# A change to a kernel

A Trainium2 kernel in raw Bass for eight cores. Each change is traced through the code before it is run; then its result is given, and at the end why.

## The inputs

From the reference program:

~~~python
kernel_name = 'mk_macaron_d1_jaxref_r8_21c69f'
_drawn_inputs = setup_inputs
def setup_inputs(seed: int=0):
    np.random.seed(seed)
    _w = jnp.asarray
    def _L0_attn_setup():
        import jax, jax.numpy as jnp
        import numpy as np
        HIDDEN = 256
        HEADS = 16
        HEAD_DIM = HIDDEN // HEADS
        key = jax.random.key(seed)
        kx, kq, kk, kv, ko = jax.random.split(key, 5)
        s = 1.0 / np.sqrt(HIDDEN)
        return {'x': jax.random.normal(kx, (2, 256, HIDDEN), dtype=jnp.float32), 'Wq': jax.random.normal(kq, (HIDDEN, HIDDEN), dtype=jnp.float32) * s, 'Wk': jax.random.normal(kk, (HIDDEN, HIDDEN), dtype=jnp.float32) * s, 'Wv': jax.random.normal(kv, (HIDDEN, HIDDEN), dtype=jnp.float32) * s, 'Wo': jax.random.normal(ko, (HIDDEN, HIDDEN), dtype=jnp.float32) * s}
    _L0_attn_in = _L0_attn_setup()
    def _L0_ffn_setup():
        import jax, jax.numpy as jnp
        import numpy as np
        HID = 256
        INTER = 1024
        NEXP = 8
        TOPK = 2
        EPS = 1e-05
        def _mock_fused_moe(x, selected_experts, routing_weights, expert_weight):
            y = jnp.einsum('bsh,hd->bsd', x, expert_weight)
            scale = routing_weights.sum(axis=-1, keepdims=True)
            return y * scale
        key = jax.random.key(seed)
        ks = jax.random.split(key, 6)
        s = lambda fan_in: 1.0 / np.sqrt(fan_in)
        return {'hidden_states': jax.random.normal(ks[0], (4, 512, HID), dtype=jnp.float32), 'gate_w': jax.random.uniform(ks[1], (HID, NEXP), jnp.float32, -s(HID), s(HID)), 'up_w': jax.random.uniform(ks[2], (HID, INTER), jnp.float32, -s(HID), s(HID)), 'down_w': jax.random.uniform(ks[3], (INTER, HID), jnp.float32, -s(INTER), s(INTER)), 'expert_weight': jax.random.normal(ks[4], (HID, HID), dtype=jnp.float32), 'ln_gamma': jnp.ones((HID,), jnp.float32), 'ln_beta': jnp.zeros((HID,), jnp.float32)}
    _L0_ffn_in = _L0_ffn_setup()
    _d = {'L0_attn_x': _L0_attn_in['x'], 'L0_attn_Wq': _L0_attn_in['Wq'], 'L0_attn_Wk': _L0_attn_in['Wk'], 'L0_attn_Wv': _L0_attn_in['Wv'], 'L0_attn_Wo': _L0_attn_in['Wo'], 'L0_ffn_gate_w': _L0_ffn_in['gate_w'], 'L0_ffn_up_w': _L0_ffn_in['up_w'], 'L0_ffn_down_w': _L0_ffn_in['down_w'], 'L0_ffn_expert_weight': _L0_ffn_in['expert_weight'], 'L0_ffn_ln_gamma': _L0_ffn_in['ln_gamma'], 'L0_ffn_ln_beta': _L0_ffn_in['ln_beta']}
    _x0 = _d['L0_attn_x']
    _d['L0_attn_x'] = jax.random.normal(jax.random.fold_in(jax.random.key(seed), 1), (1, 2048, 256), dtype=_x0.dtype)
    del _x0
    return _d
def setup_inputs(seed=0):
    import zlib
    import numpy as np
    out = dict(_drawn_inputs(seed))
    spreads = {'L0_ffn_ln_gamma': (1.0, 0.2), 'L0_ffn_ln_beta': (0.0, 0.1)}
    factors = {}
    for name, (base, spread) in spreads.items():
        noise = np.random.default_rng([zlib.crc32(name.encode()), seed]).standard_normal(out[name].shape)
        drawn = base * np.exp(spread * noise) if base else spread * noise
        out[name] = jnp.asarray(drawn.astype(out[name].dtype))
    for name, factor in factors.items():
        out[name] = (out[name] * factor).astype(out[name].dtype)
    return out
~~~

## The kernel

This version passes the check below. Parts that the changes do not touch are left out, as marked.

~~~python
from contextlib import ExitStack
from concourse import mybir
F32 = mybir.dt.float32
F32R = mybir.dt.float32r
BF16 = mybir.dt.bfloat16
ALU = mybir.AluOpType
ACT = mybir.ActivationFunctionType
AX = mybir.AxisListType
CORES = 8
P = 128
S = 2048
D = 256
I = 1024
E = 8
H = 16
DH = D // H
KC = D // P
IC = I // P
CH = 512
NC = S // CH
TC = CH // P
# ... lines 22 to 30 stand in the diff
PARTS = 6 * DH
NSH = 3
NPR = 4
EPS = 1e-5
LOWEST = -3.0e38
SCALE = float(DH) ** -0.5
KB = 1024
OWNC = NC
TURN_AFTER = 3
TURN_B = 5
T0_ALONE = 12
BEFORE_T1 = 4
# ... lines 43 to 57 stand in the diff
                    for j in range(G):
                        steps.append(("max", t, G * g + j, s))
# ... lines 60 to 65 left out
        for at, g in turns:
# ... lines 67 to 69 left out
    early, late = maxima(0), maxima(1)
    def feed(rows, n, kind):
        while n > 0 and rows:
            step, t, *what = rows.pop(0)
            if step != "pause":
                add((kind, *what) if step == "max" else (step, t, *what))
            n -= step in ("max", "pause")
# ... lines 77 to 94 stand in the diff
                add(("stack", c))
            add(("v", c, j))
            if upcoming and j == 1:
                statistics("a", upcoming)
        if upcoming:
            normal_rows("a", upcoming)
# ... lines 101 to 114 left out
    for c in range(NC):
        last = c == NC - 1
        for i in range(IC):
# ... lines 118 to 126 left out
            if c == 0 and i == IC - 1:
                statistics("a", c + 1)
# ... lines 129 to 138 stand in the diff
            if j:
                add(("norm", v - 1))
            if last:
                feed(early, 1, "max0")
# ... lines 143 to 165 left out
    for j in range(TC):
# ... lines 167 to 171 left out
        if j == 0:
            normal_rows("b", NC - 1)
        if j < 3:
            feed(early, 1, "max0m")
# ... lines 176 to 184 stand in the diff
    def score(n):
        nonlocal done
        for _ in range(n):
            if done < len(steps):
                add(("s", done))
            if done >= LAG:
                add(("pv", done - LAG))
                t, g, kt = steps[done - LAG]
                if kt == CORES * (t + 1) - 1:
                    add(("acc", t, g))
                elif kt == 1 and NG * t + g:
                    add(("accT", t - (g == 0), (g - 1) % NG))
                elif (t, g, kt) == (1, 0, 3):
                    add(("attT", 0))
                elif (t, g, kt) == (1, 0, 5):
                    add(("proj", 0))
            done += 1
    score(T0_ALONE)
    for _ in range((NG * CORES - T0_ALONE) // 2):
        score(2)
        feed(late, 1, "max1")
    feed(late, BEFORE_T1, "max1")
    for _ in range(NG * CORES):
        score(1)
        feed(late, 1, "max1")
        score(1)
    feed(late, len(late), "max1")
    score(LAG)
# ... lines 213 to 231 left out
ORDER, STEPS = make_order()
def numbered(*kinds):
    found = [e for e in ORDER if e[0] in kinds]
    return {e: n for n, e in enumerate(found)}
# ... lines 236 to 257 stand in the diff
        def tiny(name, shape, dt=F32):
            nonlocal small
            size = 4 if dt == F32 else 2
            for k in shape[1:]:
                size *= k
# ... lines 263 to 271 stand in the diff
        sd = tiny("sd", [P, TC])
        rs = tiny("rs", [P, TC])
        stat2 = tiny("stat2", [P, 6])
        mv2 = tiny("mv2", [P, 2, 2])
# ... lines 276 to 280 left out
        mxp = tiny("mxp", [P, OT, H, OT])
# ... lines 282 to 296 left out
        xT = [[at(f"xT{b}{k}", 56.0625 + 8 * b + 4 * k, [P, KC, CH], F32R) for k in range(2)] for b in range(2)]
# ... lines 298 to 305 left out
        wp = [[at(f"wp{m}{k}", 118.0625 + 4 * m + 2 * k, [P, KC, D], F32R) for k in range(2)] for m in range(3)]
# ... lines 307 to 310 left out
        raw_d = at("raw_d", 148.0625, [P, IC, D], F32)
        raw_g = at("raw_g", 156.0625, [P, KC, YW], F32)
        raw_w = at("raw_w", 158.1875, [P, 3, KC, D], F32)
        hT_own = [at(f"hT_own{k}", 140.0625 + 8 * k, [P, IC, OWN], F32R) for k in range(2)]
# ... lines 315 to 322 stand in the diff
        sums = at("sums", 204.5625, [P, G, P], F32)
        att = at("att", 201.0625, [P, D], F32)
        attT = at("attT", 203.5625, [P, KC, P], F32)
        ident16 = at("ident16", 206.5625, [P, P], BF16)
        mrow = at("mrow", 206.8125, [NSH * G, P], BF16)
        ones = at("ones", 204.5625, [P - PARTS, CH], BF16)
        K = K_early + K_late
        ps = ctx.enter_context(nc.psum_tensor("ps", [P, 8, CH], F32))
        k_parts_d = nc.dram_tensor("k_parts_d", (KC, 3, P, S), BF16).ap()
        q_parts_d = nc.dram_tensor("q_parts_d", (KC, 3, P, OWN), BF16).ap()
# ... lines 333 to 358 stand in the diff
        m_loaded = sem("m_loaded")
        acc_zeroed = sem("acc_zeroed")
        qk_done, exp_done, pv_done = (sem(n) for n in ("qk_done", "exp_done", "pv_done"))
        acc_out, acc_turned, att_ready, att_turned, attT_ready = (
# ... lines 363 to 369 stand in the diff
            return P * tiles_of(c)
        def hidden(c):
            return hT_own if c == OWNC else hT
        def diagonal(e):
            t, g, kt = STEPS[e]
            return kt >= CORES * t
        SPLIT_FFN = 3 + TC
        STACK = 16 * 3 * KC
        def shared_free(event):
            n = SHARED[event]
            if not n:
                return None
# ... lines 382 to 388 stand in the diff
            if kind == "accT":
                return att_ready, NG * what[0] + what[1] + 1
            if kind == "attT":
# ... lines 392 to 395 left out
        def bank_of(event):
            return 6 + MOE_RING[event] % 2 if event in MOE_RING else 2 + UP_RING[event] % 2
        def ring_free(ring, event):
            n = ring[event]
            if n < 2:
                return None
            kind, *what = next(e for e, m in ring.items() if m == n - 2)
            if kind == "up":
                return relu_done, IC * what[0] + what[1] + 1
            if kind == "k":
                return rest_done, KC * what[0] + what[1] + 1
            if kind in ("max0", "max0m"):
                return max0_free, MAX0[(kind, *what)] + 1
            if kind == "moe":
                return moe_scaled, what[0] + 1
            if kind == "s":
# ... lines 412 to 427 stand in the diff
                             up_w.rearrange("(c p) n -> p c n", p=P)[:, :, k * half:(k + 1) * half]).then_inc(loaded, 16)
# ... lines 429 to 440 stand in the diff
            def stack(dst, first, src, repeat, done):
                r = first
                for part in range(3):
                    n = 3 - part
                    if repeat:
                        rows = src[part:part + 1].broadcast_to([n, *src.shape[1:]])
                    else:
                        rows = src[0:n].rearrange("a (d h) s -> (a d) h s", h=H)
                    sp.dma_start(dst[r:r + n * DH // KC], rows).then_inc(done, 16)
                    r += n * DH // KC
            for event in ORDER:
# ... lines 452 to 465 stand in the diff
                        if c == 0:
                            sp.wait_ge(w_hi, SPLIT_FFN + 3)
                            sp.wait_ge(w_lo, SPLIT_FFN + 3)
                        if c >= 2:
                            sp.wait_ge(y_done, NT)
# ... lines 471 to 474 left out
                    sp.wait_ge(part_l, KC * c + w + 1)
                    chunk = k_parts_d[:, :, :, c * CH:(c + 1) * CH]
                    sp.dma_start(chunk[w].rearrange("a d s -> d a s"), parts[:, w]).then_inc(parts_stored[w], 16)
                elif kind == "stack":
                    c = what[0]
# ... lines 480 to 486 stand in the diff
                    for w in range(KC):
                        sp.dma_start(tile[w].rearrange("a d s -> d a s"), q_parts[:, :, w]).then_inc(q_parts_stored, 16)
                elif kind == "q_stack":
                    t = what[0]
                    tile = q_parts_d[:, :, :, t * P:(t + 1) * P]
                    sp.wait_ge(q_parts_stored, 16 * KC * (t + 1))
# ... lines 493 to 501 left out
            for j in range(OT):
                sp.wait_ge(x_done, NT + j + 1)
                sp.dma_start(out[j * P:(j + 1) * P, :], x_own[:, j, :]).then_inc(out_stored, 16)
            sp.wait_ge(out_stored, 16 * OT)
        @block.gpsimd
        def _(gp):
            count = [0]
            def link(ins):
                count[0] += 1
                ins.then_inc(pool, 1)
                gp.wait_ge(pool, count[0])
# ... lines 513 to 521 stand in the diff
                c, j = chunk_of(v)
                gp.wait_ge(gb_ready, 2)
                nc.gpsimd.tensor_tensor(x_tile(c, j), x_tile(c, j), bet[:], ALU.add).then_inc(x_beta, 1)
            for event in ORDER:
                kind, *what = event
                if kind == "up":
                    c, i = what
                    u = IC * c + i
                    gp.wait_ge(relu_done, u + 1)
                    if u >= 2:
                        gp.wait_ge(lo_done, u - 1)
                    r = relu[:, u % 2, 0:width(c)]
# ... lines 534 to 554 stand in the diff
                    t, g = what
                    n = NG * t + g
                    gp.wait_ge(top_ready, n + 1)
                    if n:
                        gp.wait_ge(top_turned, n)
# ... lines 560 to 565 left out
        def _(act):
            def weight_hi(dst, src, loaded, n):
                act.wait_ge(loaded, n)
                nc.scalar.copy(dst, src).then_inc(w_hi, 1)
            def square(c, u):
                act.wait_ge(relu_done, u + 1)
                if u % IC == 0 and c:
                    act.wait_ge(y_done, TC * c)
# ... lines 574 to 576 left out
                nc.scalar.activation(sd[:, 0:n], mv[:, 0:n, 1], ACT.Sqrt, bias=eps_t[:, 0:1]).then_inc(sd_ready, 1)
            def turned_hi(event):
# ... lines 579 to 586 stand in the diff
            for event in ORDER:
                kind, *what = event
# ... lines 589 to 631 left out
                elif kind == "k":
# ... lines 633 to 637 left out
                    nc.scalar.copy(parts[:, n % 2, 0], ps[:, bank_of(event), :]).then_inc(part_h, 1)
                elif kind == "k2":
                    n = KC * what[0] + what[1]
                    act.wait_ge(rest_done, n + 1)
                    nc.scalar.copy(parts[:, n % 2, 1], rest[:, n % 2]).then_inc(part_m, 1)
                elif kind == "v":
                    c, j = what
                    t = TC * c + j
                    act.wait_ge(vj_done, t + 1)
# ... lines 647 to 671 stand in the diff
                    if e >= NPR:
                        act.wait_ge(pv_done, e - NPR + 1)
                    nc.scalar.activation(pr[:, e % NPR, :, q0:P], ps[:, bank_of(event), :].rearrange("p (j q) -> p j q", j=G)[:, :, q0:P],
# ... lines 675 to 691 left out
        def _(v_):
# ... lines 693 to 697 left out
            def weight_lo(dst, src, hi, n):
                v_.wait_ge(w_hi, n)
                nc.vector.tensor_tensor(dst, src, hi.bitcast(F32), ALU.subtract).then_inc(w_lo, 1)
            stats_count = [0]
            def ln_stats(part, c, j):
                if part == "b":
                    v_.wait_ge(x_done, TC * c + j + 1)
                elif c == OWNC:
                    v_.wait_ge(x2_ready, j + 1)
                elif c == 0:
                    v_.wait_ge(tile_loaded[j], 16)
                else:
                    v_.wait_ge(x_loaded[c], 16)
                stats_count[0] += 1
                nc.vector.bn_stats(stat[:, j], x_tile(c, j)).then_inc(stats_done, 1)
            def ln_mean(part, c):
                v_.wait_ge(stats_done, stats_count[0])
                for j in range(tiles_of(c)):
                    last = nc.vector.bn_aggr(mv[:, j], stat[:, j])
                last.then_inc(mv_ready, 1)
            def ln_rows(part, c):
# ... lines 719 to 726 left out
                for j in range(n):
                    last = nc.vector.tensor_scalar(xn[:, j], x_tile(c, j), mv[:, j, 0:1], rs[:, j:j + 1], ALU.subtract, ALU.mult)
# ... lines 729 to 740 left out
            def masked_max(scores, first, w, dst):
                return nc.vector.tensor_tensor_reduce(scores, scores, mask[:, first:first + w], 1.0, LOWEST, ALU.add, ALU.max, dst)
            nc.vector.memset(eps_t[:], EPS).then_inc(eps_ready, 1)
            for event in ORDER:
# ... lines 745 to 765 left out
                elif kind == "up":
# ... lines 767 to 777 left out
                    if c == 0 and i == 3:
                        v_.wait_ge(gb_loaded, 32)
# ... lines 780 to 789 stand in the diff
                    k = v % 2
                    v_.wait_ge(moe_done, v + 1)
                    link(nc.vector.max(top8[:], ps[:, bank_of(event), D:YW]))
                    nc.vector.tensor_tensor(route[:, k:k + 1], top8[:, 0:1], top8[:, 1:2], ALU.add).then_inc(route_ready, 1)
                elif kind == "down":
# ... lines 795 to 798 left out
                    nc.vector.tensor_tensor(y[:, k], ps[:, 4 + Y_RING[event] % 2, 0:D], moe[:, k], ALU.add).then_inc(y_summed, 1)
# ... lines 800 to 807 left out
                elif kind == "norm":
# ... lines 809 to 815 left out
                    xt = x_tile(c, j)
                    nc.vector.scalar_tensor_tensor(xt, yh[:, k], rs2[:, k:k + 1], xt, ALU.mult, ALU.add).then_inc(x_done, 1)
                elif kind == "k":
                    n = KC * what[0] + what[1]
                    v_.wait_ge(part_h, n + 1)
# ... lines 821 to 827 stand in the diff
                        v_.wait_ge(q_part_l, t)
                    nc.vector.tensor_tensor(q_rest[:], ps[:, 0, 0:KC * P].rearrange("p (k n) -> p k n", k=KC), q_parts[:, 0],
                                            ALU.subtract).then_inc(q_rest_done, 1)
                elif kind in ("max0", "max0m"):
# ... lines 832 to 838 stand in the diff
                    n = MAX1[event]
                    v_.wait_ge(max1_full, n + 1)
                    b = 2 + 2 * (n % 2)
                    scores = ps[:, b:b + 2, :].rearrange("p a n -> p (a n)")
# ... lines 843 to 849 stand in the diff
                    last = [(n, e) for e, n in (MAX1 if t else MAX0).items() if e[1] == G * g + G - 1 and e[2] == 1][0]
                    v_.wait_ge(max1_free if t else max0_free, last[0] + 1)
                    nc.vector.tensor_reduce(mcol[:, t, G * g:G * g + G], mxp[:, t, G * g:G * g + G, :], AX.X, ALU.max).then_inc(top_ready, 1)
                elif kind == "mturn":
# ... lines 854 to 857 left out
                    nc.vector.tensor_copy(mrow[:], ps[0:NSH * G, 0, 0:P]).then_inc(mrow_ready, 1)
# ... lines 859 to 861 left out
                elif kind == "accT":
# ... lines 863 to 869 left out
                    nc.vector.tensor_tensor(att[:, G * DH * g:G * DH * (g + 1)].rearrange("p (j d) -> p j d", j=G), heads[:, :, 0:DH],
                                            inv[:].rearrange("p (j a) -> p j a", a=1).broadcast_to([P, G, DH]), ALU.mult).then_inc(att_ready, 1)
# ... lines 872 to 878 stand in the diff
            def wait(what):
                if what:
                    pe.wait_ge(*what)
            def turn(event):
# ... lines 883 to 885 left out
                if bank == 0:
                    wait(shared_free(event))
                elif TURN[event] > 1:
                    pe.wait_ge(xT_lo, TURN[event] - 1)
                for j in range(OT):
                    for k in range(KC):
                        mm = nc.tensor.transpose(ps[:, bank, k * OWN + P * j:k * OWN + P * j + P], xn[:, OT * h + j, P * k:P * k + P], ident[:])
                mm.then_inc(turned, 1)
            def product(dst, lhs, rhs, chunks):
                n = 0
                for k in chunks:
                    for a, b in ((0, 0), (0, 1), (1, 0)):
                        mm = nc.tensor.matmul(dst, lhs(a, k), rhs(b, k), start=(n == 0), stop=(n == 3 * len(chunks) - 1))
                        n += 1
                return mm
            def turned_rows(c):
                n = TURN[("turn", "a", c, tiles_of(c) // OT - 1)] + 1
                pe.wait_ge(xT_hi, n)
                pe.wait_ge(xT_lo, n)
            def normed_rows(c):
                n = TURN[("turn", "b", c, 1)] + 1
                pe.wait_ge(xT_hi, n)
                pe.wait_ge(xT_lo, n)
            pe.wait_ge(consts_ready, 1)
            for event in ORDER:
# ... lines 911 to 940 left out
                elif kind in ("down0", "down"):
# ... lines 942 to 947 left out
                    for i in range(IC // 2) if kind == "down0" else range(IC // 2, IC):
# ... lines 949 to 953 left out
                        for m, (a, b) in enumerate(((0, 0), (0, 1), (1, 0))):
                            mm = nc.tensor.matmul(ps[:, 4 + Y_RING[ring] % 2, 0:D], hid[a][:, i, P * j:P * j + P], wd[b][:, i, :],
# ... lines 956 to 958 left out
                elif kind == "k":
# ... lines 960 to 962 left out
                    if (c, w) == (0, 0):
                        pe.wait_ge(w_hi, SPLIT_FFN + 3)
                        pe.wait_ge(w_lo, SPLIT_FFN + 3)
                    wait(ring_free(UP_RING, event))
                    xt = xT[c % 2]
                    product(ps[:, bank_of(event), :], lambda a, k: wp[1][a][:, k, P * w:P * w + P], lambda b, k: xt[b][:, k, :],
                            range(KC)).then_inc(pj_done, 1)
                elif kind == "v":
                    c, j = what
                    wait(ring_free(Y_RING, event))
# ... lines 973 to 991 stand in the diff
                        pe.wait_ge(q_cleared, 1)
# ... lines 993 to 996 left out
                    wait(ring_free(ring_of(event), event))
                    nc.tensor.matmul(ps[:, bank_of(event), :], Q[:, 0, h, :], K[s][:, h, :], start=True, stop=True).then_inc(max0_full, 1)
                elif kind == "max1":
                    h, s = what
                    n = MAX1[event]
                    if n == 0:
                        pe.wait_ge(q_stacked[1], STACK)
# ... lines 1004 to 1010 stand in the diff
                            pe.wait_ge(ones_loaded[c], 16)
                    if n >= 2:
                        pe.wait_ge(max1_free, n - 1)
                    for c in range(2):
                        mm = nc.tensor.matmul(ps[:, 2 + 2 * (n % 2) + c, :], Q[:, 1, h, :], K[2 * s + c][:, h, :], start=True, stop=True)
                    mm.then_inc(max1_full, 1)
                elif kind == "mturn":
# ... lines 1018 to 1024 stand in the diff
                elif kind == "s":
                    e = what[0]
                    t, g, kt = STEPS[e]
                    if kt == 0:
                        pe.wait_ge(m_loaded, 16 * (NG * t + g + 1))
# ... lines 1030 to 1040 stand in the diff
                                              Q[:, t, h, q0:P], start=not diagonal(e), stop=True,
                                              skip_group_check=diagonal(e))
                    mm.then_inc(qk_done, 1)
# ... lines 1044 to 1050 stand in the diff
                    if kt == 0 and NG * t + g:
                        pe.wait_ge(acc_out, NG * t + g)
                    for j in range(G):
                        mm = nc.tensor.matmul(ps[32 * j:32 * j + DH + 1, 1, P * g + q0:P * g + P], V[:, kt, G * g + j, :], pr[:, e % NPR, j, q0:P],
                                              start=(kt == 0), stop=(kt == CORES * (t + 1) - 1))
                    mm.then_inc(pv_done, 1)
                elif kind == "accT":
                    t, g = what
                    pe.wait_ge(acc_out, NG * t + g + 1)
                    wait(shared_free(event))
                    nc.tensor.transpose(ps[:, 0, 0:P], sums[:, g], ident[:]).then_inc(acc_turned, 1)
                elif kind == "attT":
# ... lines 1063 to 1065 left out
                    for k in range(KC):
                        mm = nc.tensor.transpose(ps[:, 0, P * k:P * k + P], att[:, P * k:P * k + P], ident[:])
                    mm.then_inc(att_turned, 1)
                elif kind == "proj":
# ... lines 1070 to 1073 left out
                    for k in range(KC):
                        mm = nc.tensor.matmul(ps[:, 0, 0:D], attT[:, k, :], wo[:, k, :], start=(k == 0), stop=(k == KC - 1))
                    mm.then_inc(proj_done, 1)
def kernel(L0_attn_x, L0_attn_Wq, L0_attn_Wk, L0_attn_Wv, L0_attn_Wo, L0_ffn_gate_w, L0_ffn_up_w, L0_ffn_down_w,
# ... lines 1078 to 1083 left out
    shared = {
# ... lines 1085 to 1089 left out
        "up_w": np.ascontiguousarray(L0_ffn_up_w),
        "down_w": np.ascontiguousarray(L0_ffn_down_w),
        "expert_w": np.ascontiguousarray(L0_ffn_expert_weight),
# ... lines 1093 to 1103 stand in the diff
    build(nc, *args, res)
    r = run_bass_kernel_spmd(nc, [{f"in_{n}": a for n, a in one.items()} for one in ins], core_ids=list(range(CORES)))
    return np.stack([r.results[k]["res"] for k in range(CORES)], axis=1).reshape(1, S, D)
~~~

## The check

Each version is built for the chip and then run in the instruction-level simulator with its race detector on. The run must end, and the outputs must be finite and agree with the reference within bounds. A version can fail by a data race, a semaphore race, a deadlock, NaN or inf, wrong values, a read of memory that it has not written, or a refusal by the build. The simulator fills memory that was never written with NaN and refuses most reads of bytes that still belong to an earlier tile.

## Change 1, to the kernel above

~~~diff
--- before.py
+++ after.py
@@ -22,9 +22,10 @@
 NT = S // P
 OWN = S // CORES
 OT = OWN // P
-QC = CH // CORES
-BLOCK = P * CORES
-BAND = P // CORES
+HALF = P * CORES
+OTHERS = CORES - 1
+TILES = HALF // P
+HOME = {(0, 0): 0, (2, 0): 1}
 G = 4
 NG = H // G
 YW = D + E
@@ -43,15 +44,19 @@
 LAG = 3
 def tiles_of(c):
     return TC if c < NC else OT
-def first_key_width(t, kt):
-    return max(0, BAND * (kt - CORES * t))
+def first_query(t, kt):
+    n = kt - TILES * t
+    return 0 if n < 1 else P * (n - 1) // OTHERS // 2 * 2
+def last_query(t, kt):
+    n = kt - TILES * t
+    return P if n < 1 else (P * n - 1) // OTHERS + 1
 def make_order():
     order = []
     add = order.append
     def maxima(t):
         steps, pieces = [], 0
         turns = []
-        together = 1 if t else 2
+        together = NG if t else 2
         for first in range(0, NG, together):
             for s in range(2):
                 for g in range(first, first + together):
@@ -77,18 +82,15 @@
             while rows and rows[0][0] not in ("max", "pause"):
                 add(rows.pop(0))
     def keys_values(c, tile=None, upcoming=None):
+        if tile is not None:
+            add(("q", tile))
         for w in range(KC):
             add(("k", c, w))
             if tile is not None and w == 0:
-                add(("qp", tile))
-        if tile == OT - 1:
-            add(("qt", tile))
-            add(("qt2", tile))
+                add(("q2", tile))
         for j in range(TC):
             if j < KC:
                 add(("k2", c, j))
-            if tile is not None and tile < OT - 1 and j < 2:
-                add((("qt", "qt2")[j], tile))
             if j == 1:
                 if tile is not None:
                     add(("q_stack", tile))
@@ -129,10 +131,12 @@
                 normal_rows("a", c + 1)
             if last:
                 feed(early, 1, "max0m")
-        if c:
-            add(("own", c - 1))
         if c and not last:
-            keys_values(c - 1, 0 if c == NC - 2 else None, c + 1)
+            keys_values(c - 1, 0 if c == 1 else None, c + 1)
+        if last:
+            add(("q", OT - 1))
+            add(("q2", OT - 1))
+            add(("q_stack", OT - 1))
         for j in range(TC):
             v = TC * c + j
             add(("moe", v))
@@ -176,9 +180,8 @@
     for h in range(KC):
         add(("turn", "b", NC - 1, h))
     add(("preexp",))
-    add(("own", NC - 1))
     add(("zero",))
-    keys_values(NC - 1, OT - 1)
+    keys_values(NC - 1)
     feed(early, len(early), "max0")
     steps = [(t, g, kt) for t in range(OT) for g in range(NG) for kt in range(CORES * (t + 1))]
     done = 0
@@ -236,22 +239,22 @@
 TURN = numbered("turn")
 LN = {e[1:3]: n for e, n in numbered("mean").items()}
 UP_RING = numbered("up", "k", "max0")
-Y_RING = numbered("down", "v", "qp")
-SHARED = {e: n for n, e in enumerate(e for e in ORDER if e[0] in ("qt", "mturn", "accT", "attT", "proj")
+Y_RING = numbered("down", "v")
+SHARED = {e: n for n, e in enumerate(e for e in ORDER if e[0] in ("q", "mturn", "accT", "attT", "proj")
                                      or e[0] == "turn" and e[3] == 0)}
 MOE_RING = numbered("moe", "max0m", "s")
 MAX0 = numbered("max0", "max0m")
 MAX1 = numbered("max1")
 MTURN = numbered("mturn")
 GROUP_END = {(t, g): n + 1 for n, (t, g, kt) in enumerate(STEPS)}
-def build(nc, x_in, core_row, wqT, wkT, wvT, woT, gate_w, up_w, down_w, expert_w, gamma, beta, out):
+def build(nc, x_in, need_col, need_row, wqT, wkT, wvT, woT, gate_w, up_w, down_w, expert_w, gamma, beta, out):
     def at(name, kb, shape, dt):
         return nc.alloc_sbuf_tensor_at(name, shape, dt, offset=16512 + int(kb * KB))
     with ExitStack() as ctx:
         def sem(name):
             return ctx.enter_context(nc.semaphore(name))
         ident = at("ident", 0, [P, P], F32)
-        mask = at("mask", 0.5, [P, BLOCK], F32)
+        mask = at("mask", 0.5, [P, HALF], F32)
         gam = at("gam", 4.5, [P, D], F32)
         bet = at("bet", 5.5, [P, D], F32)
         small = 6.5 * KB
@@ -263,9 +266,8 @@
             t = at(name, small / KB, shape, dt)
             small += -(-size // 32) * 32
             return t
-        slots = tiny("slots", [P, BAND])
-        ahead = tiny("ahead", [P, BAND], BF16)
-        row = tiny("row", [P, 1])
+        query_row = tiny("query_row", [P, 1])
+        need = tiny("need", [P, TILES])
         eps_t = tiny("eps_t", [P, 1])
         stat = tiny("stat", [P, TC, 6])
         mv = tiny("mv", [P, TC, 2])
@@ -315,8 +317,8 @@
         V = at("V", 172.0625, [P, NT, H, DH + 1], F32)
         Q = at("Q", 189.0625, [P, OT, H, P], BF16)
         x_own = at("x_own", 197.0625, [P, OT, D], F32)
-        xT_own = [at(f"xT_own{k}", 199.0625 + k, [P, KC, P], F32R) for k in range(2)]
-        q_rows = at("q_rows", 201.0625, [P, D], F32)
+        ahead = at("ahead", 199.0625, [P, TILES, P], BF16)
+        queries = at("queries", 201.0625, [P, P], F32)
         q_parts = at("q_parts", 202.0625, [P, 3, KC, P], BF16)
         q_rest = at("q_rest", 203.5625, [P, KC, P], F32)
         wo = at("wo", 52.0625, [P, KC, D], F32)
@@ -333,26 +335,26 @@
         tile_loaded = [sem(f"tile_loaded{k}") for k in range(TC)]
         x_loaded = [sem(f"x_loaded{c}") for c in range(NC)]
         wu_loaded, wu2_loaded, wd_loaded, wg_loaded = (sem(n) for n in ("wu_loaded", "wu2_loaded", "wd_loaded", "wg_loaded"))
-        wp_loaded, wo_loaded, gb_loaded, row_loaded = (sem(n) for n in ("wp_loaded", "wo_loaded", "gb_loaded", "row_loaded"))
+        wp_loaded, wo_loaded, gb_loaded, need_loaded = (sem(n) for n in ("wp_loaded", "wo_loaded", "gb_loaded", "need_loaded"))
         consts_ready, iota_ready, masks_ready = sem("consts_ready"), sem("iota_ready"), sem("masks_ready")
         w_hi, w_lo, gb_ready, eps_ready, act_own = (sem(n) for n in ("w_hi", "w_lo", "gb_ready", "eps_ready", "act_own"))
         ones_ready, v_ones, q_cleared = sem("ones_ready"), sem("v_ones"), sem("q_cleared")
         dve, pool = sem("dve"), sem("pool")
         stats_done, mv_ready, sd_ready, xn_ready = (sem(n) for n in ("stats_done", "mv_ready", "sd_ready", "xn_ready"))
-        turned, xT_hi, xT_lo, own_copied = (sem(n) for n in ("turned", "xT_hi", "xT_lo", "own_copied"))
+        turned, xT_hi, xT_lo = (sem(n) for n in ("turned", "xT_hi", "xT_lo"))
         up_done, relu_done, sq_done, hi_done, lo_done = (sem(n) for n in ("up_done", "relu_done", "sq_done", "hi_done", "lo_done"))
         moe_done, y_done, route_ready, moe_scaled, y_summed = (
             sem(n) for n in ("moe_done", "y_done", "route_ready", "moe_scaled", "y_summed"))
         mv2_ready, sd2_ready, yh_ready, x_beta, x_done = (sem(n) for n in ("mv2_ready", "sd2_ready", "yh_ready", "x_beta", "x_done"))
-        own_gathered, out_stored = sem("own_gathered"), sem("out_stored")
+        out_stored = sem("out_stored")
         pj_done, part_h, rest_done, part_m, part_l = (sem(n) for n in ("pj_done", "part_h", "rest_done", "part_m", "part_l"))
         vj_done, v_done = sem("vj_done"), sem("v_done")
         parts_stored = [sem(f"parts_stored{w}") for w in range(KC)]
         q_parts_stored = sem("q_parts_stored")
         k_stacked = [sem(f"k_stacked{c}") for c in range(NC)]
         ones_loaded = [sem(f"ones_loaded{c}") for c in range(NC)]
-        qp_done, q_rows_done, q_turned, q_part_h, q_rest_done, q_part_m, q_part_l = (
-            sem(n) for n in ("qp_done", "q_rows_done", "q_turned", "q_part_h", "q_rest_done", "q_part_m", "q_part_l"))
+        q_done, q_part_h, q_rest_done, q_part_m, q_part_l = (
+            sem(n) for n in ("q_done", "q_part_h", "q_rest_done", "q_part_m", "q_part_l"))
         q_stacked = [sem(f"q_stacked{t}") for t in range(OT)]
         max0_full, max0_free, max1_full, max1_free = (sem(n) for n in ("max0_full", "max0_free", "max1_full", "max1_free"))
         top_ready, m_parts_ready, top_turned, mrow_ready = (sem(n) for n in ("top_ready", "m_parts_ready", "top_turned", "mrow_ready"))
@@ -363,7 +365,11 @@
             sem(n) for n in ("acc_out", "acc_turned", "att_ready", "att_turned", "attT_ready"))
         proj_done, x2_ready = sem("proj_done"), sem("x2_ready")
         def x_tile(c, j):
-            return x_own[:, j] if c == OWNC else x[:, c % 2, j]
+            if c == OWNC:
+                return x_own[:, j]
+            if (c, j) in HOME:
+                return x_own[:, HOME[c, j]]
+            return x[:, c % 2, j]
         def chunk_of(v):
             return min(v // TC, OWNC), v - TC * min(v // TC, OWNC)
         def width(c):
@@ -382,7 +388,7 @@
             kind, *what = next(e for e, m in SHARED.items() if m == n - 1)
             if kind == "turn":
                 return xT_lo, TURN[(kind, *what)] + 1
-            if kind == "qt":
+            if kind == "q":
                 return q_rest_done, what[0] + 1
             if kind == "mturn":
                 return mrow_ready, MTURN[(kind, *what)] + 1
@@ -412,16 +418,17 @@
                 return exp_done, what[0] + 1
             if kind == "down":
                 return y_summed, what[0] + 1
-            if kind == "v":
-                return v_done, TC * what[0] + what[1] + 1
-            return q_rows_done, what[0] + 1
+            return v_done, TC * what[0] + what[1] + 1
         block = ctx.enter_context(nc.Block())
         @block.sync
         def _(sp):
-            def rows(c):
-                return x_in[c * CH:(c + 1) * CH, :].rearrange("(t p) d -> p t d", p=P)
+            def load_rows(c):
+                first = 1 if (c, 0) in HOME else 0
+                if first:
+                    sp.dma_start(x_tile(c, 0), x_in[c * CH:c * CH + P, :]).then_inc(x_loaded[c], 16)
+                sp.dma_start(x[:, c % 2, first:], x_in[c * CH + first * P:(c + 1) * CH, :].rearrange("(t p) d -> p t d", p=P)).then_inc(x_loaded[c], 16)
             for k in range(TC):
-                sp.dma_start(x[:, 0, k, :], x_in[k * P:(k + 1) * P, :]).then_inc(tile_loaded[k], 16)
+                sp.dma_start(x_tile(0, k), x_in[k * P:(k + 1) * P, :]).then_inc(tile_loaded[k], 16)
             half = I // 2
             for k, loaded in enumerate((wu_loaded, wu2_loaded)):
                 sp.dma_start(raw_u[:, :, k * half:(k + 1) * half],
@@ -429,12 +436,13 @@
             sp.dma_start(raw_g[:, :, 0:D], expert_w.rearrange("(c p) n -> p c n", p=P)).then_inc(wg_loaded, 16)
             sp.dma_start(raw_g[:, :, D:YW], gate_w.rearrange("(c p) n -> p c n", p=P)).then_inc(wg_loaded, 16)
             sp.dma_start(raw_d[:], down_w.rearrange("(c p) n -> p c n", p=P)).then_inc(wd_loaded, 16)
-            sp.dma_start(x[:, 1], rows(1)).then_inc(x_loaded[1], 16)
+            load_rows(1)
             sp.dma_start(gam[:], gamma.rearrange("(a d) -> a d", a=1).broadcast_to([P, D])).then_inc(gb_loaded, 16)
             sp.dma_start(bet[:], beta.rearrange("(a d) -> a d", a=1).broadcast_to([P, D])).then_inc(gb_loaded, 16)
             for m, w in enumerate((wqT, wkT, wvT)):
                 sp.dma_start(raw_w[:, m], w.rearrange("(c p) n -> p c n", p=P)).then_inc(wp_loaded, 16)
-            sp.dma_start(row[:], core_row).then_inc(row_loaded, 16)
+            sp.dma_start(need[:], need_col).then_inc(need_loaded, 16)
+            sp.dma_start(mask[:], need_row.rearrange("(a k) -> a k", a=1).broadcast_to([P, HALF])).then_inc(need_loaded, 16)
             def ones_rows(c):
                 sp.wait_ge(ones_ready, 2)
                 sp.dma_start(K[c][PARTS:P], ones[:].rearrange("r (a s) -> r a s", a=1).broadcast_to([P - PARTS, H, CH])).then_inc(ones_loaded[c], 16)
@@ -452,14 +460,9 @@
                 kind, *what = event
                 if kind == "rows" and what[0] == "b":
                     c = what[1]
-                    sp.wait_ge(x_done, TC * (c + 1))
-                    for j in range(TC):
-                        q = QC * c + BAND * j
-                        sp.dma_start(x_own[q % P:q % P + BAND, q // P, :], x[0:P:CORES, c % 2, j, :]).then_inc(own_gathered, 16)
                     if c + 2 < NC:
                         sp.wait_ge(xn_ready, LN[("b", c)] + 1)
-                        sp.wait_ge(own_gathered, 16 * TC * (c + 1))
-                        sp.dma_start(x[:, c % 2], rows(c + 2)).then_inc(x_loaded[c + 2], 16)
+                        load_rows(c + 2)
                 elif kind == "k2":
                     c, w = what
                     if w == 0:
@@ -480,7 +483,7 @@
                     for half, stored in enumerate(parts_stored):
                         sp.wait_ge(stored, 16 * (c + 1))
                         stack(K[c], half * PARTS // KC, k_parts_d[half, :, :, c * CH:(c + 1) * CH], False, k_stacked[c])
-                elif kind == "qt2":
+                elif kind == "q2":
                     t = what[0]
                     sp.wait_ge(q_part_l, t + 1)
                     tile = q_parts_d[:, :, :, t * P:(t + 1) * P]
@@ -513,9 +516,9 @@
             link(nc.gpsimd.memset(ident[:], 0.0))
             nc.gpsimd.affine_select(out=ident[:], in_=ident[:], compare_op=ALU.not_equal, fill=1.0, base=0,
                                     pattern=[[-1, P]], channel_multiplier=1).then_inc(consts_ready, 1)
-            nc.gpsimd.iota(mask[:], [[1, BLOCK]], base=0, channel_multiplier=-CORES,
+            nc.gpsimd.iota(query_row[:], [[1, 1]], base=0, channel_multiplier=1,
                            allow_small_or_imprecise_dtypes=True).then_inc(iota_ready, 1)
-            nc.gpsimd.iota(slots[:], [[-CORES, BAND]], base=0, channel_multiplier=1,
+            nc.gpsimd.iota(queries[:], [[1, P]], base=0, channel_multiplier=0,
                            allow_small_or_imprecise_dtypes=True).then_inc(iota_ready, 1)
             nc.gpsimd.memset(V[:, :, :, DH:DH + 1], 1.0).then_inc(v_ones, 1)
             def beta(v):
@@ -534,21 +537,11 @@
                     nc.gpsimd.tensor_tensor(sq[:, u % 2, 0:width(c)], r, r, ALU.mult).then_inc(sq_done, 1)
                 elif kind == "moe":
                     beta(what[0])
-                elif kind == "own":
-                    c = what[0]
-                    n = TURN[("turn", "b", c, 1)] + 1
-                    gp.wait_ge(xT_hi, n)
-                    gp.wait_ge(xT_lo, n)
-                    if c >= 2:
-                        gp.wait_ge(qp_done, 1)
-                    q = QC * (c % 2)
-                    nc.gpsimd.tensor_copy(xT_own[0][:, :, q:q + QC], xT[c % 2][0][:, :, 0:CH:CORES].bitcast(F32))
-                    nc.gpsimd.tensor_copy(xT_own[1][:, :, q:q + QC], xT[c % 2][1][:, :, 0:CH:CORES].bitcast(F32)).then_inc(own_copied, 1)
                 elif kind == "k2":
                     n = KC * what[0] + what[1]
                     gp.wait_ge(part_m, n + 1)
                     nc.gpsimd.tensor_tensor(parts[:, n % 2, 2], rest[:, n % 2], parts[:, n % 2, 1], ALU.subtract).then_inc(part_l, 1)
-                elif kind == "qt2":
+                elif kind == "q2":
                     gp.wait_ge(q_part_m, what[0] + 1)
                     nc.gpsimd.tensor_tensor(q_parts[:, 2], q_rest[:], q_parts[:, 1], ALU.subtract).then_inc(q_part_l, 1)
                 elif kind == "top":
@@ -579,8 +572,6 @@
                 c, h = event[2:]
                 n = TURN[event]
                 act.wait_ge(turned, n + 1)
-                if event[1] == "a" and 2 <= c < NC:
-                    act.wait_ge(own_copied, c - 1)
                 nc.scalar.copy(xT[c % 2][0][:, :, OWN * h:OWN * h + OWN], ps[:, event[3], :].rearrange("p (k n) -> p k n", k=KC)).then_inc(xT_hi, 1)
             act.wait_ge(eps_ready, 1)
             nc.scalar.activation(scratch[:], eps_t[:], ACT.Sqrt).then_inc(act_own, 1)
@@ -647,25 +638,19 @@
                     if t == 0:
                         act.wait_ge(v_ones, 1)
                     nc.scalar.copy(V[:, t, :, 0:DH], ps[:, 4 + Y_RING[event] % 2, 0:D].rearrange("p (h d) -> p h d", h=H)).then_inc(v_done, 1)
-                elif kind == "qp":
+                elif kind == "q":
                     t = what[0]
-                    act.wait_ge(qp_done, t + 1)
-                    if t:
-                        act.wait_ge(q_turned, t)
-                    nc.scalar.copy(q_rows[:], ps[:, 4 + Y_RING[event] % 2, 0:D]).then_inc(q_rows_done, 1)
-                elif kind == "qt":
-                    t = what[0]
-                    act.wait_ge(q_turned, t + 1)
+                    act.wait_ge(q_done, t + 1)
                     if t:
                         act.wait_ge(q_parts_stored, 16 * KC * t)
                     nc.scalar.copy(q_parts[:, 0], ps[:, 0, 0:KC * P].rearrange("p (k n) -> p k n", k=KC)).then_inc(q_part_h, 1)
-                elif kind == "qt2":
+                elif kind == "q2":
                     act.wait_ge(q_rest_done, what[0] + 1)
                     nc.scalar.copy(q_parts[:, 1], q_rest[:]).then_inc(q_part_m, 1)
                 elif kind == "s":
                     e = what[0]
                     t, g, kt = STEPS[e]
-                    q0 = first_key_width(t, kt)
+                    q0 = first_query(t, kt)
                     act.wait_ge(qk_done, e + 1)
                     if e == 0:
                         act.wait_ge(lo_done, IC * NC)
@@ -780,10 +765,13 @@
                         nc.vector.tensor_scalar(gam[:], gam[:], 0.5, None, ALU.mult).then_inc(gb_ready, 1)
                         nc.vector.tensor_scalar(bet[:], bet[:], 0.5, None, ALU.mult).then_inc(gb_ready, 1)
                     if c == 0 and i == 5:
-                        v_.wait_ge(row_loaded, 16)
+                        v_.wait_ge(need_loaded, 32)
                         v_.wait_ge(iota_ready, 2)
-                        nc.vector.tensor_scalar(mask[:], mask[:], row[:, 0:1], LOWEST, ALU.is_gt, ALU.mult).then_inc(masks_ready, 1)
-                        nc.vector.tensor_scalar(ahead[:], slots[:], row[:, 0:1], LOWEST, ALU.is_gt, ALU.mult).then_inc(masks_ready, 1)
+                        nc.vector.tensor_scalar(mask[:], mask[:], query_row[:, 0:1], LOWEST, ALU.is_gt, ALU.mult).then_inc(masks_ready, 1)
+                        for n in range(TILES):
+                            q0, q1 = first_query(0, n), last_query(0, n)
+                            nc.vector.tensor_scalar(ahead[:, n, q0:q1], queries[:, q0:q1], need[:, n:n + 1], LOWEST,
+                                                    ALU.is_lt, ALU.mult).then_inc(masks_ready, 1)
                         nc.vector.tensor_copy(ident16[:], ident[:]).then_inc(masks_ready, 1)
                 elif kind == "moe":
                     v = what[0]
@@ -821,7 +809,7 @@
                     if n >= 2:
                         v_.wait_ge(part_l, n - 1)
                     nc.vector.tensor_tensor(rest[:, n % 2], ps[:, bank_of(event), :], parts[:, n % 2, 0], ALU.subtract).then_inc(rest_done, 1)
-                elif kind == "qt":
+                elif kind == "q":
                     t = what[0]
                     v_.wait_ge(q_part_h, t + 1)
                     if t:
@@ -832,7 +820,7 @@
                     h, s = what
                     v_.wait_ge(max0_full, MAX0[event] + 1)
                     if MAX0[event] == 0:
-                        v_.wait_ge(masks_ready, 3)
+                        v_.wait_ge(masks_ready, 2 + TILES)
                     masked_max(ps[:, bank_of(event), :], CH * s, CH, mxp[:, 0, h, s:s + 1]).then_inc(max0_free, 1)
                 elif kind == "max1":
                     h, s = what
@@ -843,7 +831,7 @@
                     if s == 0:
                         last = nc.vector.tensor_reduce(mxp[:, 1, h, 0:1], scores, AX.X, ALU.max)
                     else:
-                        last = masked_max(scores, 0, BLOCK, mxp[:, 1, h, 1:2])
+                        last = masked_max(scores, 0, HALF, mxp[:, 1, h, 1:2])
                     last.then_inc(max1_free, 1)
                 elif kind == "top":
                     t, g = what
@@ -872,7 +860,7 @@
                 elif kind == "proj":
                     t = what[0]
                     v_.wait_ge(proj_done, t + 1)
-                    v_.wait_ge(own_gathered, 16 * TC * NC)
+                    v_.wait_ge(x_done, TC * NC)
                     nc.vector.tensor_tensor(x_own[:, t], ps[:, 0, 0:D], x_own[:, t], ALU.add).then_inc(x2_ready, 1)
         @block.tensor
         def _(pe):
@@ -973,19 +961,19 @@
                     xt = xT[c % 2]
                     product(ps[:, 4 + Y_RING[event] % 2, 0:D], lambda a, k: xt[a][:, k, P * j:P * j + P], lambda b, k: wp[2][b][:, k, :],
                             range(KC)).then_inc(vj_done, 1)
-                elif kind == "qp":
+                elif kind == "q":
                     t = what[0]
-                    pe.wait_ge(own_copied, 2 * (t + 1))
-                    wait(ring_free(Y_RING, event))
-                    product(ps[:, 4 + Y_RING[event] % 2, 0:D], lambda a, k: xT_own[a][:, k, :], lambda b, k: wp[0][b][:, k, :],
-                            range(KC)).then_inc(qp_done, 1)
-                elif kind == "qt":
-                    t = what[0]
-                    pe.wait_ge(q_rows_done, t + 1)
+                    c = next(c for (c, j), home in HOME.items() if home == t)
+                    normed_rows(c)
+                    if t == 0:
+                        pe.wait_ge(w_hi, SPLIT_FFN + 3)
+                        pe.wait_ge(w_lo, SPLIT_FFN + 3)
                     wait(shared_free(event))
-                    for k in range(KC):
-                        mm = nc.tensor.transpose(ps[:, 0, P * k:P * k + P], q_rows[:, P * k:P * k + P], ident[:])
-                    mm.then_inc(q_turned, 1)
+                    xt = xT[c % 2]
+                    for w in range(KC):
+                        mm = product(ps[:, 0, P * w:P * w + P], lambda a, k: wp[0][a][:, k, P * w:P * w + P],
+                                     lambda b, k: xt[b][:, k, 0:P], range(KC))
+                    mm.then_inc(q_done, 1)
                 elif kind in ("max0", "max0m"):
                     h, s = what
                     if MAX0[event] == 0:
@@ -1004,7 +992,6 @@
                         pe.wait_ge(rest_done, KC * NC)
                         pe.wait_ge(max0_free, len(MAX0))
                         pe.wait_ge(v_done, NT)
-                        pe.wait_ge(q_rows_done, OT)
                     if (h, s) == (0, 1):
                         for c in (2, 3):
                             pe.wait_ge(k_stacked[c], STACK)
@@ -1018,7 +1005,7 @@
                     t, g = what
                     pe.wait_ge(m_parts_ready, MTURN[event] + 1)
                     if MTURN[event] == 0:
-                        pe.wait_ge(masks_ready, 3)
+                        pe.wait_ge(masks_ready, 2 + TILES)
                     wait(shared_free(event))
                     nc.tensor.matmul(ps[0:NSH * G, 0, 0:P], m_parts[:].rearrange("p a h -> p (a h)"), ident16[:],
                                      start=True, stop=True).then_inc(top_turned, 1)
@@ -1030,11 +1017,13 @@
                     if g == 0 and kt % TC == 0:
                         pe.wait_ge(ones_loaded[kt // TC], 16)
                     wait(ring_free(MOE_RING, event))
-                    q0 = first_key_width(t, kt)
+                    q0 = first_query(t, kt)
                     if diagonal(e):
-                        band = ps[:, bank_of(event), :].rearrange("p (j q) -> p j q", j=G)[:, :, q0:q0 + BAND]
-                        nc.tensor.matmul(band, ident16[:], ahead[:].rearrange("p (a q) -> p a q", a=1).broadcast_to([P, G, BAND]),
-                                         start=True, stop=False, skip_group_check=True)
+                        q1 = last_query(t, kt)
+                        band = ps[:, bank_of(event), :].rearrange("p (j q) -> p j q", j=G)[:, :, q0:q1]
+                        late = ahead[:, kt - TILES * t, q0:q1].rearrange("p (a q) -> p a q", a=1)
+                        nc.tensor.matmul(band, ident16[:], late.broadcast_to([P, G, q1 - q0]), start=True, stop=False,
+                                         skip_group_check=True)
                     for j in range(G):
                         h = G * g + j
                         mm = nc.tensor.matmul(ps[:, bank_of(event), j * P + q0:j * P + P], K[kt // TC][:, h, P * (kt % TC):P * (kt % TC) + P],
@@ -1044,7 +1033,7 @@
                 elif kind == "pv":
                     e = what[0]
                     t, g, kt = STEPS[e]
-                    q0 = first_key_width(t, kt)
+                    q0 = first_query(t, kt)
                     pe.wait_ge(exp_done, e + 1)
                     if e == 0:
                         pe.wait_ge(acc_zeroed, 1)
@@ -1093,11 +1082,17 @@
         "gamma": np.ascontiguousarray(L0_ffn_ln_gamma),
         "beta": np.ascontiguousarray(L0_ffn_ln_beta),
     }
-    x = np.asarray(L0_attn_x).reshape(OWN, CORES, D)
+    x = np.asarray(L0_attn_x).reshape(S, D)
+    first = HALF - P
     ins = []
     for r in range(CORES):
-        turn = [r] + [k for k in range(CORES) if k != r]
-        ins.append({"x": np.ascontiguousarray(x[:, turn]).reshape(S, D), "core_row": np.full((P, 1), r, np.float32), **shared})
+        own = [CORES * i + r for i in range(OWN)]
+        others = [CORES * i + k for i in range(OWN) for k in range(CORES) if k != r]
+        rows = own[:P] + others[:first] + own[P:] + others[first:]
+        need = [i for i in range(P)] + [i + (k > r) for i in range(P) for k in range(CORES) if k != r]
+        need = np.array(need, np.float32)
+        ins.append({"x": np.ascontiguousarray(x[rows]), "need_col": np.ascontiguousarray(need.reshape(TILES, P).T), "need_row": need,
+                    **shared})
     nc = bacc.Bacc("TRN2", target_bir_lowering=False, num_devices=CORES)
     args = [nc.dram_tensor(f"in_{n}", a.shape, mybir.dt.from_np(a.dtype), kind="ExternalInput").ap() for n, a in ins[0].items()]
     res = nc.dram_tensor("res", (OWN, D), F32, kind="ExternalOutput").ap()
~~~

### Trace

1. Hunks in order.
 - Constants: BAND, BLOCK and QC go; HALF=1024, OTHERS=7, TILES=8, HOME={(0,0):0,(2,0):1} come.
 - `first_key_width` becomes `first_query`/`last_query`. `together` becomes NG for t=1.
 - Order: `qp/qt/qt2/own` become `q/q2`; the second q tile is issued in the last chunk.
 - Rings: Y_RING loses `qp`; SHARED (bank 0) takes `q`.
 - Inputs: `need_col` and `need_row` replace `core_row`. `mask` is now loaded by DMA.
 - SBUF: slots, ahead and row leave the small area; query_row and need enter. xT_own and q_rows become ahead (199.0625) and queries (201.0625).
 - Semaphores: row_loaded becomes need_loaded; own_copied, own_gathered, q_rows_done and q_turned go; qp_done becomes q_done.
 - `x_tile` sends HOME tiles to x_own. `load_rows` may issue two DMAs, both on x_loaded[c].
 - SP loses the gather. Pool loses `own` and has new iotas. ACT loses the own_copied wait and gains `q`.
 - DVE builds the masks; masks_ready goes from 3 to 2+TILES. The `proj` wait becomes x_done.
 - PE has `q` and new bands. The host reorders rows.

2. Query ranges. n=0: 0 to 128. n=1: first 0, last 127//7+1=19. n=4: 384//7=54, even, so 54; last 511//7+1=74. n=7: 768//7=109, made even 108; last 895//7+1=128. Key i of another core k needs query >= i+(k>r). Blocked queries therefore end at i, at most (128n-1)//7, inside q1. Queries below q0 precede every i in the tile. The ranges hold for t=1 as well, since its others start at i=128 and need is relative.

3. Are the masks right? `mask` gets need_row on every partition; `is_gt` against query_row[p]=p marks need > query. `ahead` is queries < need. Both give LOWEST where blocked. The counts are 1+8+1=10, which equals `2 + TILES`; need_loaded gets 16+16 and is waited at 32. Agrees.

4. Space. The small area loses 128+64+32 bytes and gains 32+32. `ahead` takes 8·128·2=2048 bytes, ending at 201.0625, where `queries` starts; its 512 bytes end at 201.5625, before q_parts at 202.0625. `att` overlays queries, but is written by DVE after its own wait for masks_ready 2 + TILES, which covers the DVE mask reads. What else may share 197 to 202 early is in left-out lines.

5. Band matmul: `ident16` by `late`, [128, G, q1-q0], start=True, clears the bank's bits; the four score matmuls with start=False add on band columns and overwrite elsewhere. By the Trainium skill's PSUM page that is the rule for bits cleared by a first matmul over the bank. At kt=0 q0 is 0, so PV starts over all 128 columns.

6. Bank 0 with `q`: PE waits `shared_free`, writes, and increments q_done. ACT copies to q_parts[:,0] after q_done t+1; DVE subtracts after q_part_h t+1 and increments q_rest_done, which the next user of bank 0 waits for. PE, ACT and DVE touch the bank in turn. q_parts is reused only after `q_parts_stored` 16·2·t. Closed by `return q_rest_done, what[0] + 1`.

7. Removed waits. `own_copied` guarded xT against Pool's reads; Pool no longer reads xT. PE reads xT[c%2] for `q` before the later `turn` in its program order, and matmuls complete in order, so ACT's rewrite after `turned` follows. max1's wait on q_rows_done guarded a `qp` copy from bank 4/5, which no longer exists. Weight preparation relative to ("q",0) is in left-out ACT lines.

8. Does dropping the gather free x too soon? For c=0, `load_rows(2)` follows `sp.wait_ge(xn_ready, LN[("b", c)] + 1)`, and xn is the last reader of x[:,0]. x_own[:,1] has no earlier user. The residual lands in x_own through `norm`; `proj` waits x_done 16. The host order matches: x_own row i is token 8i+r, as the final stack expects.

9. x_loaded counts. For c=1 and c=3, `first`=0 and one DMA gives 16. For c=2, (2,0) is in HOME, so `first`=1. One DMA writes `x_tile(2, 0)`, that is x_own[:,1], with `.then_inc(x_loaded[c], 16)`. A second writes x[:,0,1:4], also with `.then_inc(x_loaded[c], 16)`. The total is 32. Nothing on SP separates the two, so both are in flight together.

10. Who waits? `ln_stats("a",2,j)`: c is neither OWNC nor 0, so the line is `v_.wait_ge(x_loaded[c], 16)`. It is printed in full and the diff does not touch it. Does 16 identify either transfer? No: either DMA's increment, or a mix of engine completions from both, reaches 16. The Trainium skill's DMA page says exactly this of two DMAs in flight on one semaphore, and that completion is not FIFO per issuing engine.

11. Is there a later wait on 32? For j=0..3 the same branch is used, always 16. After it, `bn_stats(stat[:, j], x_tile(2, j))` reads x_own[:,1] or x[:,0,1..3], which the other DMA may still be writing. The second DMA carries three 128 KiB tiles against one, so it will commonly be the later. No printed line before the statistics closes this.

12. Remaining: tile (0,0) uses tile_loaded[0], its own semaphore, one DMA. The need_loaded, wp_loaded and gb_loaded pattern counts full totals, unlike x_loaded[2].

13. Weighing. Masks, bands, bank 0 and host order hold. The certain fault is the wait for 16 on x_loaded[2], which two unordered increments of 16 can meet. It stands at the wait itself, before the read it fails to order. The consequence would be a data race of bn_stats with the second DMA, so B is the nearest alternative. Forecast: a semaphore race is reported on x_loaded[2].

Verdict before the run: it fails with a semaphore race (chance of passing: 4 in 100).

### Result

The version failed with a semaphore race.

~~~text
SemaphoreRace: DVE (I-1572) waits for semaphore $106 x_loaded2 >= 16, which can be met by SP (I-141) (incremented it to 16) and also by SP (I-142) (incremented it to 32): on hardware the wait may pass after either.
~~~

## Trying a fix

Steps 9 to 11 found it. SP's I-141 and I-142 are the two DMAs of `load_rows(2)`, which raise `x_loaded2` to 16 and then to 32. DVE's I-1572 is the wait for 16 in `ln_stats`. The repair must make chunk 2 wait for both DMAs.

~~~diff
--- before.py
+++ after.py
@@ -693,5 +693,5 @@
                     v_.wait_ge(tile_loaded[j], 16)
                 else:
-                    v_.wait_ge(x_loaded[c], 16)
+                    v_.wait_ge(x_loaded[c], 32 if (c, 0) in HOME else 16)
                 stats_count[0] += 1
                 nc.vector.bn_stats(stat[:, j], x_tile(c, j)).then_inc(stats_done, 1)
~~~

Chunk 2 now waits for 32, its whole total, so neither DMA can stand in for the other; chunks 1 and 3 have one DMA and keep 16. Both DMAs are issued before the statistics need them, so no new deadlock is expected. The remaining risk is a fault that this one hid: an early overlap of `x_own`, `ahead` or `queries` with a buffer placed in left-out lines, or an unguarded reuse. Steps 2 to 8 make that the smaller likelihood. Chance of passing: 85 in 100.

The patched version deadlocked.

~~~text
DeadlockException: Deadlock detected!
simulate(): machine quiescent with 13 timeline(s) still parked — deadlock:
  Core 0: DVE waits for PE, PE waits for SP, SP waits for DVE.
  Core 0: DVE is stuck at I-2145 (TensorReduce, kernel.py:832): max1_full (Sem179) is 14 and must be >= 15. PE I-3940 (Matmult, kernel.py:1002) would add 1, but comes 10 instructions after I-3928, where PE is stuck; 17 more instructions would add to it.
  Core 0: PE is stuck at I-3928 (EventSemaphore, just before kernel.py:1029): m_loaded (Sem185) is 64 and must be >= 80. SP I-236 (DMACopy, kernel.py:501) would add 16, but SP is stuck at it; 3 more instructions would add to it.
  Core 0: SP is stuck at I-236 (DMACopy, kernel.py:501): mrow_ready (Sem184) is 
~~~

### A second try, on top of the first

The first fault is gone, and one that it hid now shows. `make_order` feeds (32 - 12) // 2 = 10 `max1` steps during tile 0 and `BEFORE_T1` = 4 more, so PE issues 14 before step (1, 0, 0), which waits for `m_loaded` 16 * 5 = 80. DVE is at the 15th, so `max1_full` is 14. The change's `together = NG if t else 2` orders all 16 heads of s=0 before any of s=1, so group 0's maxima end at the 20th step. SP waits for that row at I-236; the message is cut there. PE would issue the missing steps only after its own wait. Group 0's row has to come within 14 steps: with `together` 1 its maxima end at the 8th. A larger `BEFORE_T1` would also depend on turn spacing in left-out lines.

~~~diff
--- before.py
+++ after.py
@@ -57,5 +57,5 @@
         steps, pieces = [], 0
         turns = []
-        together = NG if t else 2
+        together = 1 if t else 2
         for first in range(0, NG, together):
             for s in range(2):
~~~

Group g's maxima then end at step 8(g + 1), and 14 + 8g steps precede its first score, the spacing with which the kernel passed before the change. The new host order, masks and query bands do not depend on it, and `top` looks up its last maximum by head and half. The risk left is a wrong value or a race in the attention part that the deadlock hid, such as a band or a reused buffer; the trace found those sound. Chance of passing: 88 in 100.

The patched version passed the check.

The pass confirms both causes. `32 if (c, 0) in HOME else 16` cures the early wait. `together = 1 if t else 2` cures the deadlock, at the cost of the one line of the change that put all four head groups of tile 1 together. A `BEFORE_T1` large enough for the twenty maxima up to the last of group 0's eight, and for its turn, is another place to mend, untested here. The second try's 14 + 8g counts steps asked of `feed`, and it does not hold as a count of maxima for group 3: it gives 38, while tile 1 has 32. The lines that place the turns are left out, so that the later groups' rows come in time rests on the passing run. The patched version was not run on a chip.

## Why change 1 failed

For the load, the rule is on the DMA page of the Trainium skill: two DMAs in flight on one semaphore can meet a wait early, and completion is not FIFO per issuing engine. Before the change one DMA of 16 loaded each chunk after the first, so 16 meant all of it. By that page's rule a chip is exposed too: `bn_stats` could read rows still being written (not run).

The deadlock follows from program order. An engine stopped at a wait issues nothing behind it, so whatever that wait needs of this engine, directly or through other engines, has to stand ahead of it in its own stream. With `together` 1 for tile 1, group 0's eight maxima came within the 14 steps that PE issues before tile 1's first score.

The trace in hindsight. The right cause of the first message was reached, in steps 9 and 10. The deadlock behind it was missed: step 1 lists "`together` becomes NG for t=1", but no step counts the maxima against the score that needs them.

Step 4 is false: "The small area loses 128+64+32 bytes". With BAND = 128 // 8 = 16, slots take 64, ahead 32 and row a padded 32, 128 in all; the gain of 32+32 is right. The verdict does not depend on it.

Step 12 counts wp_loaded among waits for full totals, but its wait is not printed; steps 4 and 7 admit left-out lines. The named consequence, an unordered `bn_stats` read, is the same fault, and the patched version removes it. The patched version's pass supports the masks, bands, bank 0 and row order in the simulator.

To carry over. When a change splits one load into several DMAs on the same semaphore, recompute the total and check every wait on it, including lines the diff leaves untouched, against the full sum. When it regroups interleaved work, count again whether each result is issued before the step that waits for it.
